# A change to a kernel

A Trainium2 kernel in raw Bass. Each change is traced through the code before it is run; then its result is given, and at the end why.

## The inputs

The reference program's inputs, by name, type and shape:

~~~text
x: float32 [64, 64, 128]
ctx_2048: float32 [64, 64, 256]
L0_xattn_w_qkv: float32 [384, 128]
L0_xattn_w_proj: float32 [128, 128]
L0_xattn_b_proj: float32 [128]
L0_ffn_router_w: float32 [8, 128]
L0_ffn_actor_w1: float32 [50, 128]
L0_ffn_actor_b1: float32 [50]
L0_ffn_actor_w2: float32 [6, 50]
L0_ffn_actor_b2: float32 [6]
L0_ffn_gate_w: float32 [8, 336, 128]
L0_ffn_up_w: float32 [8, 336, 128]
L0_ffn_down_w: float32 [8, 128, 336]
L1_xattn_Wq: float32 [128, 1024]
L1_xattn_Wkv: float32 [256, 2048]
L1_xattn_null_kv: float32 [2, 64]
L1_xattn_Wout: float32 [1024, 128]
L1_xattn_ln_scale: float32 [128]
L1_xattn_ln_bias: float32 [128]
L1_ffn_norm_weight: float32 [128]
L1_ffn_router_w: float32 [8, 128]
L1_ffn_sw1: float32 [128, 512]
L1_ffn_sb1: float32 [512]
L1_ffn_sw2: float32 [512, 128]
L1_ffn_sb2: float32 [128]
L1_ffn_ew1: float32 [8, 128, 512]
L1_ffn_eb1: float32 [8, 512]
L1_ffn_ew2: float32 [8, 512, 128]
L1_ffn_eb2: float32 [8, 128]
~~~

## The kernel

This version passes the check below. Parts that the changes do not touch are left out, as marked.

~~~python
from contextlib import ExitStack, contextmanager
from itertools import product
import numpy as np
import concourse.bass as bass
from concourse import mybir
F32 = mybir.dt.float32
F32R = mybir.dt.float32r
ALU = mybir.AluOpType
ACT = mybir.ActivationFunctionType
AX = mybir.AxisListType
P = 128
B, N, C = 64, 64, 128
UNITS = B * N // P
GROUP = 4
GROUPS = UNITS // GROUP
ROUTED = 5
COLS = GROUP * P
H = 16
PAIRS = H // 2
D0, D1 = 8, 64
KEYS0 = 2 * N
FOUR = 4
BAND = FOUR * D0
E = 8
HIDDEN0 = 336
CHUNKS = E * HIDDEN0 // P
# ... lines 27 to 30 left out
ROW = C + 2
REGION = B * N
TILE = 512
# ... lines 34 to 49 left out
class Earlier:
    def __init__(self):
        self.sems, self.held = [], ExitStack()
# ... lines 53 to 55 left out
    def replace(self, sems, held):
        self.held.close()
        self.sems, self.held = sems, held
@contextmanager
def stage(nc, earlier):
    with ExitStack() as ctx:
        taken, held = [], ExitStack()
        ctx.sem = lambda name: taken.append(held.enter_context(nc.semaphore(name))) or taken[-1]
# ... lines 64 to 67 left out
class Mark:
    def __init__(self, ctx, nc, name, per=1):
        self.sem, self.per = ctx.sem(name), per
# ... lines 71 to 74 left out
class At:
    def __init__(self, k, j, lag, width):
        m = j - lag
        self.u, self.half = width * k + m, width // 2 * k + m // 2
        self.slot, self.slot4 = m % 2, m % 4
def pipeline(units, depth, step, width=2):
    for t in range(units + depth):
        step(lambda lag, t=t: At(t // width, t % width, lag, width), lambda lag, t=t: 0 <= t - lag < units)
def finish_stats(nc, ctx, tag, stats, mean, rstd, rms):
# ... lines 84 to 112 left out
        dve.reciprocal(rstd[:, :], root[:, :]).then_inc(ready, 1)
    def scalar(act):
# ... lines 115 to 122 stand in the diff
        def ps(name, shape):
            return ctx.enter_context(nc.psum_tensor("a_" + name, shape, F32))
        def sem(name):
            return ctx.sem("a_" + name)
# ... lines 127 to 141 left out
        prob = sb("prob", [P, 2, PAIRS, KEYS0])
        probT = sb("probT", [P, 2, PAIRS, P])
        recip = sb("recip", [P, 2, PAIRS])
        raw = sb("raw", [P, 2, 2, P])
# ... lines 146 to 151 stand in the diff
        y_ps = in_ps[:, 3, :]
        out_ps = ps("out_ps", [P, 2, 2, P])
        raw_ps = out_ps[:, 0, :, :]
# ... lines 155 to 160 stand in the diff
        v_in = [sem(f"v_in{s}") for s in range(2)]
        xn_done, biased = mark("xn_done"), mark("biased")
# ... lines 163 to 167 left out
        raw_done, turned = mark("raw", 2), mark("turned", 2)
        pv_done, recip_done, o_done = mark("pv", 2), mark("recip", 2), mark("o", 2)
        oT_ps_done, oT_done, y_done, resid_done = mark("oT_ps"), mark("oT"), mark("y"), mark("resid")
        vec_stats, act_stats, stats_ready = finish_stats(nc, ctx, "a", stats, mean, rstd, False)
# ... lines 172 to 177 stand in the diff
            for s in range(4):
                n = UNITS // 4
# ... lines 180 to 182 left out
            for dst, src in ((wqkv[:, :, :], w_qkvT), (wproj[:, :, :], w_projT), (bias_bc[:, :], b_proj),
                             (ident[:, :], consts["ident"]), (headmask[:, :], consts["headmask"])):
                sp.dma_start(dst, src).then_inc(loaded, 16)
            def step(at, on):
                if on(0):
# ... lines 188 to 191 left out
                    sp.wait_ge(cv_done.sem, cv_done.at(a.u - 2))
# ... lines 193 to 198 stand in the diff
            sp.wait_ge(filled, 16 * (UNITS + 1))
        @block.gpsimd
# ... lines 201 to 210 stand in the diff
                u = at(0).u
                slot, slot4 = at(0).slot, at(0).slot4
                pool.wait_ge(v_in[slot], at(0).half * 16 + 16)
# ... lines 214 to 216 left out
                for b in range(2):
                    last = pool.tensor_copy(head_values(vx[:, slot4, b, :, :]),
                                            cv[:, slot, :].rearrange("p (h d) -> p h d", h=H))
                last.then_inc(cv_done.sem, 1)
# ... lines 221 to 226 stand in the diff
                    last = pool.tensor_tensor(
                        qx[:, slot, b, :, :],
                        qT[:, slot, b * N:(b + 1) * N].unsqueeze(1).to_broadcast([P, FOUR, N]),
                        headmask[:, :].unsqueeze(2).to_broadcast([P, FOUR, N]), ALU.mult)
# ... lines 231 to 233 left out
        def _(act):
# ... lines 235 to 246 left out
            def copy_raw(a, b):
                act.wait_ge(pv_done.sem, pv_done.at(a.u, b + 1))
                act.wait_ge(turned.sem, turned.at(a.u - 1, b + 1))
                act.activation(raw[:, b, :, :], raw_ps, ACT.Copy).then_inc(raw_done.sem, 1)
# ... lines 251 to 296 left out
        def _(pe):
# ... lines 298 to 302 left out
            def scores(a):
                pe.wait_ge(qx_done.sem, qx_done.at(a.u))
                pe.wait_ge(qkv_out.sem, qkv_out.at(a.u))
                pe.wait_ge(k_in[a.slot], a.half * 16 + 16)
                pe.wait_ge(sub_done.sem, sub_done.at(a.u - 1))
                for b, t, i in product(range(2), range(2), range(FOUR)):
                    rows = slice(i * BAND, (i + 1) * BAND)
# ... lines 310 to 333 left out
            def turn_x(a, old):
# ... lines 335 to 337 left out
                pe.transpose(in_ps[:, 0, :], xn[:, a.slot, :], ident[:, :]).then_inc(xnT_ps_done.sem, 1)
            def turn_outputs(a, new):
# ... lines 340 to 343 left out
                pe.transpose(y_ps, o[:, :, :, :].rearrange("p b r d -> p (b r d)"), ident[:, :]).then_inc(oT_ps_done.sem, 1)
# ... lines 345 to 387 left out
        def _(dve):
# ... lines 389 to 398 left out
            def shift(a, b):
# ... lines 400 to 405 left out
                dve.tensor_tensor(prob[:, b, :, :].rearrange("p (i t) k -> p i t k", t=2), score_ps[:, :, b, :, :],
                                  by_band(top[:, b, :]).unsqueeze(3).to_broadcast([P, FOUR, 2, KEYS0]),
                                  ALU.subtract).then_inc(sub_done.sem, 1)
# ... lines 409 to 417 left out
            def step(at, on):
                if on(0):
                    a = at(0)
                    dve.wait_ge(xnT_ps_done.sem, xnT_ps_done.at(a.u - 2))
                    dve.tensor_scalar(xn[:, a.slot, :], x[:, bass.ds(a.u, 1), :].rearrange("p a f -> p (a f)"),
                                      mean[:, bass.ds(a.u, 1)], rstd[:, bass.ds(a.u, 1)],
                                      ALU.subtract, ALU.mult).then_inc(xn_done.sem, 1)
# ... lines 425 to 442 left out
class Tally:
    AHEAD = 8
    def __init__(self, ctx, name):
        self.sem = ctx.sem(name)
# ... lines 447 to 450 left out
class Routing:
    def __init__(self, nc, ctx):
        def sb(name, shape, dt=F32):
            return ctx.enter_context(nc.sbuf_tensor("route_" + name, shape, dt))
        self.sums = sb("sums", [P, 2, P], F32R)
        self.before = sb("before", [P, E, E])
        self.first_row = sb("first_row", [P, E])
        self.ids = sb("ids", [P, 2, UNITS])
        self.in_group = sb("in_group", [P, E])
        self.seen = sb("seen", [P, E], F32R)
        self.dest = sb("dest", [P, 2, GROUP], mybir.dt.int32)
        self.pay = sb("pay", [P, 2, GROUP, ROW])
class SplitWeights:
    def __init__(self, nc, ctx, tag, jobs, nth, raw=None):
        self.jobs, self.slots, self.nth = jobs, 3, nth
        widest = max(src.shape[1] for _, _, src in jobs)
        self.raw = (ctx.enter_context(nc.sbuf_tensor(f"{tag}_raw", [P, self.slots, widest], F32)) if raw is None
                    else raw[:, 0:self.slots * widest].rearrange("p (s n) -> p s n", n=widest))
        self.landed = [ctx.sem(f"{tag}_w_landed{s}") for s in range(self.slots)]
        self.hi_made = ctx.sem(f"{tag}_w_hi")
        self.pool_split, self.dve_split = ctx.sem(f"{tag}_w_pool"), ctx.sem(f"{tag}_w_dve")
    def source(self, i):
        rows, n = self.jobs[i][2].shape
        return self.raw[0:rows, i % self.slots, 0:n]
    def wait(self, eng, n):
        by_pool = n // self.nth
        if by_pool:
            eng.wait_ge(self.pool_split, by_pool)
        eng.wait_ge(self.dve_split, n - by_pool)
    def sync(self, sp, first, last):
        for i in range(first, last):
            if i >= self.slots:
                self.wait(sp, i - self.slots + 1)
            sp.dma_start(self.source(i), self.jobs[i][2]).then_inc(self.landed[i % self.slots], 16)
    def scalar(self, act, first, last):
        for i in range(first, last):
            act.wait_ge(self.landed[i % self.slots], 16 * (i // self.slots + 1))
            act.activation(self.jobs[i][0], self.source(i), ACT.Copy).then_inc(self.hi_made, 1)
    def rest(self, eng, first, last, is_pool):
        for i in range(first, last):
            if (i % self.nth == self.nth - 1) == is_pool:
                hi, lo, _ = self.jobs[i]
                eng.wait_ge(self.hi_made, i + 1)
                eng.tensor_tensor(lo, self.source(i), hi.bitcast(F32), ALU.subtract
                                  ).then_inc(self.pool_split if is_pool else self.dve_split, 1)
    def share(self, s, steps):
        n = len(self.jobs)
        return n * s // steps, n * (s + 1) // steps
def pieces(hi, lo, src, most=1024):
# ... lines 500 to 506 stand in the diff
    MATS = 2
# ... lines 508 to 514 left out
    START = 26
# ... lines 516 to 529 left out
    with stage(nc, earlier) as ctx:
        def sb(name, shape, dt=F32):
            return ctx.enter_context(nc.sbuf_tensor(tag + name, shape, dt))
        def ps(name, shape):
            return ctx.enter_context(nc.psum_tensor(tag + name, shape, F32))
        def sem(name):
# ... lines 536 to 544 stand in the diff
        x_hi, x_lo = (sb(f"x_{n}", [P, 2, COLS], F32R) for n in ("hi", "lo"))
        uw = sb("uw", [P, 2, COLS])
        h = sb("h", [P, HF, COLS])
        h_hi, h_lo = (sb(f"h_{n}", [P, HS, COLS], F32R) for n in ("hi", "lo"))
# ... lines 549 to 553 left out
        gt, ge = sb("gt", [P, GROUP, E, E]), sb("ge", [P, GROUP, E, E])
        rank = sb("rank", [P, GROUP, E])
# ... lines 556 to 564 stand in the diff
                 (kcode[:, :], a["kcode"]), (before[:, :, :], a["before"]))
        zg_ps, zu_ps = ps("zg", [P, ZG, COLS]), ps("zu", [P, ZU, COLS])
# ... lines 567 to 574 left out
        r_step = sem("r_step")
        gate_done, up_done, sg_done, weighed = (tally(n) for n in ("gate", "up", "sg", "weighed"))
# ... lines 577 to 600 stand in the diff
            g, rest = divmod(n - offset, S)
            return g if rest == 0 and 0 <= g < GROUPS else None
# ... lines 603 to 608 left out
            return gm[:, mixed_tiles.index(i), :]
        @block.sync
# ... lines 611 to 617 stand in the diff
                sp.wait_ge(scT_done.sem, scT_done.at(g + 1))
                sp.dma_start(gates[g, :, :], scT[:, g % 2, :]).then_inc(stored, 16)
                sp.wait_ge(stored, 16 * (g + 1))
                for i in range(len(gate_tiles)):
                    if i in whole_tiles:
                        n = whole_tiles.index(i)
                        free = last_use[whole_tiles[(n - WS) % E]] + 1
                        if n >= WS:
                            sp.wait_ge(weighed.sem, weighed.at(g * S + free))
                        elif g:
                            sp.wait_ge(weighed.sem, weighed.at((g - 1) * S + free))
                        from_dram(gw[:, n % WS, :], g, gate_tiles[i]).then_inc(gw_in[n % WS], 16)
                    else:
                        n, s = mixed_tiles.index(i), last_use[i]
                        if g:
                            sp.wait_ge(weighed.sem, weighed.at((g - 1) * S + s + 1))
                        row = 0
# ... lines 635 to 646 stand in the diff
                    pool.wait_ge(down_done.sem, down_done.at(m + 1 - HS))
                    pool.tensor_tensor(h_lo[:, m % HS, :], h[:, m % HF, :], h_hi[:, m % HS, :].bitcast(F32), ALU.subtract
                                       ).then_inc(lo_done.sem, 1)
        @block.scalar
        def _(act):
            for m in (xn_done, xhi_done, gelu_done, exp_done, scT_done, sg_done, hi_done, copied):
# ... lines 653 to 660 stand in the diff
                    act.wait_ge(fin_ps_done.sem, fin_ps_done.at(g - 1))
                    act.activation(yT[:, g % 2, :], y_ps[:, :], ACT.Copy).then_inc(copied.sem, 1)
# ... lines 663 to 680 left out
                if g is not None:
                    act.wait_ge(xT_ps_done.sem, xT_ps_done.at(g + 1))
                    act.wait_ge(up_done.sem, up_done.at((g - 1) * S if g else 0))
# ... lines 684 to 693 left out
                if g is not None:
                    act.wait_ge(scT_ps_done.sem, scT_ps_done.at(g + 1))
                    act.wait_ge(weighed.sem, weighed.at((g - 1) * S if g else 0))
                    act.activation(scT[:, g % 2, :], t_ps[0:E, :], ACT.Copy).then_inc(scT_done.sem, 1)
        @block.tensor
        def _(pe):
# ... lines 700 to 703 left out
            def three(dst, hi, lo, m_hi, m_lo, start=True, stop=True):
                pe.matmul(dst, hi, m_hi, start=start, stop=False)
                pe.matmul(dst, hi, m_lo, start=False, stop=False)
                return pe.matmul(dst, lo, m_hi, start=False, stop=stop)
            def up(n):
# ... lines 709 to 716 stand in the diff
                pe.wait_ge(weighed.sem, weighed.at(n + 1 - ZU))
                three(zu_ps[:, n % ZU, :], w_hi[:, 1, s, :], w_lo[:, 1, s, :], x_hi[:, g % 2, :], x_lo[:, g % 2, :]
                      ).then_inc(up_done.sem, 1)
            def down(n):
# ... lines 721 to 724 left out
                three(y_ps[:, :], wd_hi[:, s, :], wd_lo[:, s, :], h_hi[:, n % HS, :], h_lo[:, n % HS, :],
                      s == 0, s == S - 1).then_inc(down_done.sem, 1)
            for n in ticks:
                g = due(n, hook["xT"])
                if g is not None:
                    pe.wait_ge(xn_done.sem, xn_done.at(g + 1))
                    pe.wait_ge(scT_done.sem, scT_done.at(g))
                    for i in range(GROUP):
                        m = pe.transpose(t_ps[:, i * P:(i + 1) * P], xn[:, i, :], ident[:, :])
# ... lines 734 to 740 stand in the diff
                    for i in range(GROUP):
                        pe.matmul(logit_ps[:, i, :, :], x_of(x_hi, i), rw[:, :, :], start=True, stop=False)
                        m = pe.matmul(logit_ps[:, i, 0, :], x_of(x_lo, i), rw[:, 0, :], start=False, stop=True)
# ... lines 744 to 780 left out
        def _(dve):
# ... lines 782 to 792 left out
            wide = lambda t: t.unsqueeze(2).to_broadcast([P, GROUP, E])
# ... lines 794 to 798 left out
            def softmax(g):
# ... lines 800 to 806 left out
                dve.tensor_tensor(probs[:, :, :], probs[:, :, :], wide(red[:, :]), ALU.subtract).then_inc(soft_done.sem, 1)
# ... lines 808 to 851 left out
            def gated(n):
                dve.wait_ge(weighed.sem, weighed.at(n + 1))
                dve.wait_ge(sg_done.sem, sg_done.at(n + 1))
                dve.wait_ge(hi_done.sem, hi_done.at(n + 1 - HF))
# ... lines 856 to 863 stand in the diff
                g = due(n, hook["x_lo"])
                if g is not None:
                    dve.wait_ge(xhi_done.sem, xhi_done.at(g + 1))
                    dve.wait_ge(up_done.sem, up_done.at((g - 1) * S if g else 0))
                    dve.tensor_tensor(x_lo[:, g % 2, :], t_ps[:, :], x_hi[:, g % 2, :].bitcast(F32),
                                      ALU.subtract).then_inc(xlo_done.sem, 1)
# ... lines 870 to 886 left out
                if g is not None:
# ... lines 888 to 894 stand in the diff
        def ps(name, shape):
            return ctx.enter_context(nc.psum_tensor("c_" + name, shape, F32))
        def sem(name):
            return ctx.sem("c_" + name)
        def tally(name):
            return Tally(ctx, "c_" + name)
        def split(name, shape):
            return sb(name + "_hi", shape, F32R), sb(name + "_lo", shape, F32R)
        CC = 2
# ... lines 904 to 912 stand in the diff
        nv_hi, nv_lo = split("nv", [P, P])
# ... lines 914 to 929 left out
        zero = sb("zero", [P, 1])
        work = sb("work", [P, 2 * E * C])
        prod = work[:, :].rearrange("p (s e c) -> p s e c", s=2, e=E)
        rw = sb("rw", [P, E, C])
# ... lines 934 to 937 left out
        raw, logit, expo = (sb(n, [P, GROUP, E]) for n in ("raw", "logit", "expo"))
# ... lines 939 to 945 left out
        dest, pay = route.dest, route.pay
# ... lines 947 to 956 left out
        loaded, zeroed, shifted, negated = sem("loaded"), sem("zeroed"), sem("shifted"), sem("negated")
# ... lines 958 to 970 left out
        y_step = sem("y_step")
# ... lines 972 to 986 stand in the diff
                  (sums_raw, a["sums"].rearrange("p n f -> p (n f)")), (route.before[:, :, :], a["before"]),
                  (route.first_row[:, :], a["first_row"]), (route.ids[:, :, :], a["ids"]))
        tables_in, rw_made, rw_summed, r_step, scattered = (sem(n) for n in ("tables_in", "rw_made", "rw_summed", "r_step",
                                                                             "scattered"))
        r_var_done, r_root_done, r_scaled = tally("r_var"), tally("r_root"), tally("r_scaled")
# ... lines 992 to 998 stand in the diff
        head_rows = (slice(0, N), slice(N, P))
        def is_unit(w):
            return 0 <= w < UNITS
        def group_at(n, after):
            g, odd = divmod(n - after - 10, GROUP)
# ... lines 1004 to 1013 left out
        def _(sp):
            def context(p):
# ... lines 1016 to 1028 stand in the diff
                sp.dma_start(dst, src).then_inc(tables_in, 16)
            for p in range(4, UNITS // 2):
                context(p)
        @block.gpsimd
        def _(pool):
            for m in (hi_c, lo_c, scaled, y_scaled, multiplied, compared):
                m.credit(pool)
            pool.memset(zero[:, :], 0.0).then_inc(zeroed, 1)
            pool.wait_ge(zeroed, 1)
            def split_context(w):
                if is_unit(w):
                    p, cols = w // 2, slice(w % 2 * P, (w % 2 + 1) * P)
# ... lines 1041 to 1043 left out
                    pool.tensor_tensor(c_hi[:, p % 2, :, cols], craw[:, p % 2, :, cols],
                                       zero[:, 0:1].unsqueeze(2).to_broadcast([P, CC, P]), ALU.subtract).then_inc(hi_c.sem, 1)
                    pool.wait_ge(hi_c.sem, hi_c.at(w + 1))
                    pool.tensor_tensor(c_lo[:, p % 2, :, cols], craw[:, p % 2, :, cols],
                                       c_hi[:, p % 2, :, cols].bitcast(F32), ALU.subtract).then_inc(lo_c.sem, 1)
            def scale(w, i):
                if is_unit(w):
                    r = slice(i * QUADS, (i + 1) * QUADS)
                    half = prob[:, w % 2, r, :, :].rearrange("p r b k -> p (r b) k")
                    pool.wait_ge(inverted.sem, inverted.at(w + 1))
                    pool.tensor_tensor(half, half, recip[:, w % 2, r, :].rearrange("p r b -> p (r b)").unsqueeze(2)
                                       .to_broadcast([P, PAIRS, N]), ALU.mult).then_inc(scaled.sem, 1)
            def scale_y(w):
                if is_unit(w) and w % GROUP == GROUP - 1:
                    g = w // GROUP
                    y = y_sb[:, g % 2, :, :]
                    wide = lambda t: t[:, :].unsqueeze(1).to_broadcast([P, GROUP, C])
                    pool.wait_ge(loaded, 16 * len(small))
                    pool.wait_ge(y_normed.sem, y_normed.at(g + 1))
                    pool.tensor_tensor(y, y, wide(ln_w), ALU.mult).then_inc(y_scaled.sem, 1)
                    pool.wait_ge(y_scaled.sem, y_scaled.at(2 * g + 1))
                    pool.tensor_tensor(y, y, wide(ln_b), ALU.add).then_inc(y_scaled.sem, 1)
# ... lines 1066 to 1070 left out
            def compare(g):
# ... lines 1072 to 1075 left out
                pool.tensor_tensor(ge[:, :, :, :], by_j, by_e, ALU.subtract).then_inc(compared.sem, 1)
            def scatter(g, lo, hi):
                pool.wait_ge(dest_done.sem, dest_done.at(g + 1))
                pool.wait_ge(filled.sem, filled.at(g + 1))
                for i in range(lo, hi):
                    u, n = divmod(i, 2)
                    pool.indirect_dma_start(dest_rows, bass.IndirectOffsetOnAxis(ap=dest[:, n, u:u + 1], axis=0),
                                            pay[:, n, u, :], None).then_inc(scattered, 16)
            def route_on_pool(n):
                if n == 0:
# ... lines 1086 to 1088 left out
                    pool.tensor_tensor(route.sums[:, :, :].rearrange("p n f -> p (n f)"), sums_raw,
                                       zero[:, 0:1].to_broadcast([P, 2 * P]), ALU.subtract).then_inc(rw_made, 1)
                    pool.wait_ge(rw_made, 2)
                    weights.wait(pool, len(jobs))
# ... lines 1093 to 1113 left out
        def _(act):
# ... lines 1115 to 1124 left out
            def x_upper(w):
                if is_unit(w):
                    p, cols = w // 2, slice(w % 2 * P, (w % 2 + 1) * P)
                    act.wait_ge(turned_x.sem, turned_x.at(w + 1))
                    act.wait_ge(q_made.sem, q_made.at(max(4 * p - 4, 0)))
                    act.activation(x_hi[:, p % 2, cols], xT_ps[:, 0, :], ACT.Copy).then_inc(hi_x.sem, 1)
            def queries_out(u, i):
                if is_qk(u):
# ... lines 1133 to 1135 left out
                    act.activation(qx[:, p % 2, r:r + 2, :].rearrange("p r t -> p (r t)"), p_ps[:, i, :], ACT.Copy,
                                   scale=float(D1) ** -0.5).then_inc(q_out.sem, 1)
# ... lines 1138 to 1222 left out
        def _(pe):
# ... lines 1224 to 1230 left out
            def turn_x(w):
                if is_unit(w):
# ... lines 1233 to 1235 left out
                    pe.transpose(xT_ps[:, 0, :], xn[:, w % 4, :], ident[:, :]).then_inc(turned_x.sem, 1)
# ... lines 1237 to 1244 stand in the diff
                        pe.wait_ge(k_out.sem, k_out.at(q_count(u - 1, i)))
                    for n in range(2):
                        m = three(p_ps[:, i, n * PAIR:(n + 1) * PAIR], wq_hi[:, r0 + n, :], wq_lo[:, r0 + n, :],
                                  x_hi[:, p % 2, :], x_lo[:, p % 2, :])
                    m.then_inc(q_made.sem, 1)
# ... lines 1250 to 1257 stand in the diff
                        for cc in range(CC):
                            m = three(p_ps[:, i, n * PAIR:(n + 1) * PAIR], wk_hi[:, cc, r0 + n, :], wk_lo[:, cc, r0 + n, :],
                                      c_hi[:, p % 2, cc, :], c_lo[:, p % 2, cc, :], cc == 0, cc == CC - 1)
                    m.then_inc(k_made.sem, 1)
            def values_in(u, i):
# ... lines 1263 to 1270 stand in the diff
                        pe.wait_ge(v_out.sem, v_out.at(v_count(u - 1, i)))
                    for cc in range(CC):
                        m = three(p_ps[:, i, :], c_hi[:, p % 2, cc, cols], c_lo[:, p % 2, cc, cols],
                                  wv_hi[:, cc, i * 512:(i + 1) * 512], wv_lo[:, cc, i * 512:(i + 1) * 512],
                                  cc == 0, cc == CC - 1)
                    m.then_inc(v_made.sem, 1)
            def scores(w):
                if is_unit(w):
# ... lines 1279 to 1282 left out
                    for r in range(PAIRS):
                        for b in range(2):
                            for par in range(2):
                                rows, at = head_rows[par], w % 2 * P + b * N
# ... lines 1287 to 1317 left out
            def project(w):
                if w == -2:
                    weights.wait(pe, len(jobs))
# ... lines 1321 to 1325 left out
                if is_unit(w) and w % 2 == 0:
# ... lines 1327 to 1329 left out
                    cols = lambda t, r: t[:, p % 2, r, :, :, :].rearrange("p w b q -> p (w b q)")
# ... lines 1331 to 1368 left out
        def _(dve):
# ... lines 1370 to 1377 left out
            def x_lower(w):
                if is_unit(w):
                    p, cols = w // 2, slice(w % 2 * P, (w % 2 + 1) * P)
                    dve.wait_ge(hi_x.sem, hi_x.at(w + 1))
                    dve.tensor_tensor(x_lo[:, p % 2, cols], xT_ps[:, 0, :], x_hi[:, p % 2, cols].bitcast(F32),
                                      ALU.subtract).then_inc(lo_x.sem, 1)
# ... lines 1384 to 1401 left out
            def subtract(w):
# ... lines 1403 to 1600 left out
def sorted_experts(nc, earlier, x, stats, ident, a, rows, planes, out, route):
# ... lines 1602 to 1607 left out
    LEAD = 1
    START = LEAD + 1
# ... lines 1610 to 1612 left out
    PAY, XN = 3, 3
    W = 2 * CH * P
    with stage(nc, earlier) as ctx:
        def sb(name, shape, dt=F32):
            return ctx.enter_context(nc.sbuf_tensor(tag + name, shape, dt))
        def ps(name, shape):
            return ctx.enter_context(nc.psum_tensor(tag + name, shape, F32))
        def sem(name):
            return ctx.sem(tag + name)
# ... lines 1622 to 1626 left out
        rw = sb("rw", [P, 2, E], F32R)
        sums, before, first_row, ids, in_group, seen = (route.sums, route.before, route.first_row, route.ids, route.in_group,
                                                        route.seen)
# ... lines 1630 to 1634 left out
        own = sb("pay", [P, PAY - 1, 2, GROUP, ROW])
        pay = [own[:, s, :, :, :] for s in range(PAY - 1)] + [route.pay[:, :, :, :]]
        x_hi, x_lo = (sb(f"x_{n}", [P, XS, COLS], F32R) for n in ("hi", "lo"))
        h = sb("h", [P, HF, COLS])
        h_hi, h_lo = (sb(f"h_{n}", [P, HS, COLS], F32R) for n in ("hi", "lo"))
# ... lines 1640 to 1692 left out
        jobs = pieces(rw[:, 0, :], rw[:, 1, :], a["d_rw"])
        PREP_JOBS = len(jobs)
        half = W // 2
# ... lines 1696 to 1698 left out
        weights = SplitWeights(nc, ctx, tag + "sw", jobs, 3)
# ... lines 1700 to 1741 left out
        def _(sp):
# ... lines 1743 to 1801 left out
        def _(pool):
# ... lines 1803 to 1830 left out
        def _(act):
# ... lines 1832 to 1879 left out
        def _(pe):
# ... lines 1881 to 1966 left out
        def _(dve):
# ... lines 1968 to 2038 left out
            def tile_map():
                n = TILES - E
                wide = lambda t: t[:, :].unsqueeze(1).to_broadcast([1, n, E])
# ... lines 2042 to 2060 left out
            def step(k, c):
# ... lines 2062 to 2071 left out
                if 0 <= q < CH * JOBS:
                    dve.wait_ge(hi_done.sem, hi_done.at(q + 1))
                    dve.wait_ge(down_done.sem, down_done.at(q + 1 - HS))
                    dve.tensor_tensor(h_lo[:, q % HS, :], h[:, q % HF, :], h_hi[:, q % HS, :].bitcast(F32),
                                      ALU.subtract).then_inc(lo_done.sem, 1)
# ... lines 2077 to 2119 left out
            for g in range(GROUPS):
                tiles = x[:, g * GROUP:(g + 1) * GROUP, :]
                dve.wait_ge(fetched[g % PAY], 32 * (g // PAY + 1))
                for n in range(2):
                    dve.tensor_tensor(tiles, tiles, pay[g % PAY][:, n, :, 0:C], ALU.add).then_inc(summed.sem, 1)
                    if n == 0:
                        dve.wait_ge(summed.sem, summed.at(2 * g + 1))
def program(nc, a, rows, gates, planes, out):
    with ExitStack() as ctx:
        earlier = Earlier()
        x = ctx.enter_context(nc.sbuf_tensor("x_resid", [P, UNITS, C], F32))
# ... lines 2131 to 2141 stand in the diff
            def _(sp):
                earlier.clear(sp)
        earlier.replace([], ExitStack())
def layout(inp):
# ... lines 2146 to 2199 left out
    d["headmask"] = np.tile(np.repeat(np.eye(FOUR, dtype=np.float32), D0, axis=0), (FOUR, 1))
    return {k: np.ascontiguousarray(v) for k, v in d.items()}
def kernel(**inputs):
# ... lines 2203 to 2208 left out
    rows = nc.dram_tensor("rows_dram", (E * REGION + TILE, ROW), F32, kind="Internal").ap()
    gates = nc.dram_tensor("gates_dram", (GROUPS, E, COLS), F32, kind="Internal").ap()
# ... lines 2211 to 2215 left out
~~~

## The check

Each version is built for the chip and then run in the instruction-level simulator with its race detector on. The run must end, and the outputs must be finite and agree with the reference within bounds. A version can fail by a data race, a semaphore race, a deadlock, NaN or inf, wrong values, a read of memory that it has not written, or a refusal by the build. The simulator fills memory that was never written with NaN and refuses most reads of bytes that still belong to an earlier tile. The race detector takes semaphore waits and drains, with what follows from them, as order. Queue order serves between TensorE's matmuls and transposes, except in the row-tile case below; on another engine it does not order a compute instruction's write after an earlier compute instruction's read, whatever the distance. It also counts as data races, when nothing orders them, two engines on one PSUM bank and 32-partition quadrant, reads included; two matmuls from different row tiles of one tiling mode into one bank and quadrant; and two Pool instructions in which different Q7 cores both read or both write the same 16 partitions, the cores being counted from each operand's start partition. A wait on an engine's compute instruction covers its earlier compute instructions. Most reads of SBUF or PSUM bytes last written under another tensor's name are refused, padding included.

## Change 1, to the kernel above

~~~diff
--- before.py
+++ after.py
@@ -115,8 +115,27 @@
         act.wait_ge(asked, 1)
         act.activation(root[:, :], tmp[:, 0, :], ACT.Sqrt).then_inc(rooted, 1)
     return vector, scalar, ready
+class ExpertWeights:
+    PIECE = CHUNKS * P * 3 // 8
+    SLOTS = 4
+    def __init__(self, nc, ctx, a):
+        def split(name, shape):
+            return [ctx.enter_context(nc.sbuf_tensor(f"b_{name}_{n}", shape, F32R)) for n in ("hi", "lo")]
+        self.w_hi, self.w_lo = split("w", [P, 2, CHUNKS, P])
+        self.wd_hi, self.wd_lo = split("wd", [P, CHUNKS, C])
+        self.aw_hi, self.aw_lo = split("aw", [P, P])
+        self.rw = ctx.enter_context(nc.sbuf_tensor("b_rw", [P, 2, E], F32R))
+        flat = lambda t: t.rearrange("p s c -> p (s c)")
+        wide = CHUNKS * P
+        jobs = []
+        for m in range(2):
+            jobs += pieces(flat(self.w_hi[:, m, :, :]), flat(self.w_lo[:, m, :, :]), a["b_w"][m], wide // 3)
+        jobs += pieces(flat(self.wd_hi[:, :, :]), flat(self.wd_lo[:, :, :]), a["b_wd"], wide // 3)
+        jobs += pieces(self.rw[:, 0, :], self.rw[:, 1, :], a["b_rw"]) + pieces(self.aw_hi[:, :], self.aw_lo[:, :], a["b_aw1T"])
+        self.jobs = jobs
+        self.widest = wide // 3
 def attention0(nc, earlier, x, stats, ident, headmask, x_in, w_qkvT, w_projT, b_proj, ctx_kT, ctx_v, consts,
-               rows):
+               rows, coming):
     with stage(nc, earlier) as ctx:
         def sb(name, shape, dt=F32):
             return ctx.enter_context(nc.sbuf_tensor("a_" + name, shape, dt))
@@ -146,6 +165,8 @@
         o = sb("o", [P, 2, PAIRS, D0])
         oT = sb("oT", [P, P])
         blank = sb("blank", [P, 4 * ROW])
+        raw_w = sb("raw_w", [P, coming.SLOTS, coming.widest])
+        zero = sb("zero", [P, 1])
         score_ps = ps("score_ps", [P, FOUR, 2, 2, KEYS0])
         probT_ps = ps("probT_ps", [P, PAIRS, P])
         in_ps = ps("in_ps", [P, 4, P])
@@ -155,6 +176,8 @@
         o_ps = out_ps[:, 1, :, :].rearrange("p g (t c) -> p (g t) c", t=4)
         loaded, first_stats, zeroed, y_begun = sem("loaded"), sem("first_stats"), sem("zeroed"), sem("y_begun")
         values_begun = sem("values_begun")
+        w_landed = [sem(f"w_landed{s}") for s in range(coming.SLOTS)]
+        w_hi_made, w_lo_made = sem("w_hi_made"), sem("w_lo_made")
         blanked, filled = sem("blanked"), sem("filled")
         x_loaded = [sem(f"x_loaded{s}") for s in range(4)]
         k_in = [sem(f"k_in{s}") for s in range(2)]
@@ -172,6 +195,10 @@
         def head_values(t, r=slice(0, P)):
             return t[r, :, 0:D0]
         DEPTH = 4
+        AFTER = 4
+        def raw_of(i):
+            src = coming.jobs[i][2]
+            return raw_w[0:src.shape[0], i % coming.SLOTS, 0:src.shape[1]]
         block = ctx.block()
         @block.sync
         def _(sp):
@@ -193,6 +220,11 @@
                     sp.dma_start(cv[:, a.slot, :], ctx_v[:, bass.ds(a.u * P, P)]).then_inc(v_in[a.slot], 16)
                     some = rows[bass.ds(a.u * (8 * P), 8 * P), :].rearrange("(p n r) f -> p n (r f)", p=P, r=4)
                     sp.dma_start(some, blank[:, :].unsqueeze(1).to_broadcast([P, 2, 4 * ROW])).then_inc(filled, 16)
+                    i, odd = divmod(a.u - 1, 2)
+                    if not odd and 0 <= i < len(coming.jobs):
+                        if i >= coming.SLOTS:
+                            sp.wait_ge(w_lo_made, i - coming.SLOTS + 1)
+                        sp.dma_start(raw_of(i), coming.jobs[i][2]).then_inc(w_landed[i % coming.SLOTS], 16)
             sp.wait_ge(blanked, 1)
             pipeline(UNITS, DEPTH, step, 4)
             sp.dma_start(rows[E * REGION:, :].rearrange("(p r) f -> p (r f)", p=P), blank[:, :]).then_inc(filled, 16)
@@ -201,10 +233,22 @@
         def _(pool):
             for m in (biased, qx_done, cv_done):
                 m.credit(pool)
+            pool.memset(zero[:, :], 0.0)
             pool.memset(blank[:, :], 0.0).then_inc(blanked, 1)
             pool.memset(vx[:, :, :, :, :].rearrange("p s b h c -> p (s b h c)"), 1.0).then_inc(zeroed, 1)
             pool.wait_ge(loaded, 5 * 16)
             pool.wait_ge(zeroed, 1)
+            def split(u):
+                i, low = divmod(u - AFTER, 2)
+                if 0 <= i < len(coming.jobs):
+                    hi, lo, src = coming.jobs[i]
+                    if low:
+                        pool.wait_ge(w_hi_made, i + 1)
+                        pool.tensor_tensor(lo, raw_of(i), hi.bitcast(F32), ALU.subtract).then_inc(w_lo_made, 1)
+                    else:
+                        pool.wait_ge(w_landed[i % coming.SLOTS], 16 * (i // coming.SLOTS + 1))
+                        pool.tensor_tensor(hi, raw_of(i), zero[0:src.shape[0], 0:1].to_broadcast(list(src.shape)), ALU.subtract
+                                           ).then_inc(w_hi_made, 1)
             def step(at, on):
                 if not on(0):
                     return
@@ -221,6 +265,7 @@
                 pool.wait_ge(xn_done.sem, xn_done.at(u))
                 xu = x[:, bass.ds(u, 1), :].rearrange("p a f -> p (a f)")
                 pool.tensor_tensor(xu, xu, bias_bc[:, :], ALU.add).then_inc(biased.sem, 1)
+                split(u)
                 pool.wait_ge(qkv_out.sem, qkv_out.at(u, 3))
                 pool.wait_ge(scores_done.sem, scores_done.at(u - 2))
                 for b in range(2):
@@ -500,7 +545,7 @@
     n = src.shape[1]
     return [(hi[:, i:min(i + most, n)], lo[:, i:min(i + most, n)], src[:, i:min(i + most, n)])
             for i in range(0, n, most)]
-def experts(nc, earlier, x, stats, ident, a, gates):
+def experts(nc, earlier, x, stats, ident, a, gates, held, coming):
     tag = "b_"
     S = CHUNKS
     PLAN = chunk_plan()
@@ -536,9 +581,7 @@
             return ctx.sem(tag + name)
         def tally(name):
             return Tally(ctx, tag + name)
-        w_hi, w_lo = (sb(f"w_{n}", [P, MATS, S, P], F32R) for n in ("hi", "lo"))
-        wd_hi, wd_lo = (sb(f"wd_{n}", [P, S, C], F32R) for n in ("hi", "lo"))
-        rw = sb("rw", [P, 2, E], F32R)
+        w_hi, w_lo, wd_hi, wd_lo, rw = held.w_hi, held.w_lo, held.wd_hi, held.wd_lo, held.rw
         before = sb("before", [P, E, E])
         mean, rstd, shift = sb("mean", [P, UNITS]), sb("rstd", [P, UNITS]), sb("shift", [P, UNITS])
         xn = sb("xn", [P, GROUP, C])
@@ -556,9 +599,10 @@
         mask = sb("mask", [P, GROUP, E])
         score = sb("score", [P, GROUP, E])
         scT = sb("scT", [E, 2, COLS])
-        aw_hi, aw_lo = (sb(f"aw_{n}", [P, P], F32R) for n in ("hi", "lo"))
+        aw_hi, aw_lo = held.aw_hi, held.aw_lo
         ab1, aw2, ab2 = sb("ab1", [AH, 1]), sb("aw2", [AH, KMAX]), sb("ab2", [P, KMAX])
         kcode = sb("kcode", [P, KMAX])
+        zero, zeroed = sb("zero", [P, 1]), sem("zeroed")
         ah = sb("ah", [AH, COLS])
         al, amax = sb("al", [P, GROUP, KMAX]), sb("amax", [P, GROUP])
         small = ((ab1[:, :], a["b_ab1"]), (aw2[:, :], a["b_aw2T"]), (ab2[:, :], a["b_ab2"]),
@@ -577,24 +621,11 @@
         h_done, hi_done, lo_done, down_done = (tally(n) for n in ("h", "hi", "lo", "down"))
         copied, fin_ps_done, resid_done = tally("copied"), tally("fin_ps"), tally("resid")
         stored = sem("stored")
+        c_landed = [sem(f"c_landed{s}") for s in range(2)]
+        c_hi_made, c_lo_made = sem("c_hi_made"), sem("c_lo_made")
         gw_in = [sem(f"gw_in{i}") for i in range(WS)]
         gm_in = [sem(f"gm_in{i}") for i in range(len(mixed_tiles))]
         vec_stats, act_stats, stats_ready = finish_stats(nc, ctx, tag + "s", stats, mean, rstd, False)
-        jobs = pieces(rw[:, 0, :], rw[:, 1, :], a[tag + "rw"])
-        jobs += pieces(aw_hi[:, :], aw_lo[:, :], a["b_aw1T"])
-        PREP_JOBS = len(jobs)
-        flat = lambda t, m: t[:, m, :, :].rearrange("p s r -> p (s r)")
-        down_flat = lambda t: t[:, :, :].rearrange("p s c -> p (s c)")
-        for q in range(3):
-            cols = slice(q * S * P // 3, (q + 1) * S * P // 3)
-            for m in range(MATS):
-                jobs += pieces(flat(w_hi, m)[:, cols], flat(w_lo, m)[:, cols], a[tag + "w"][m][:, cols])
-            jobs += pieces(down_flat(wd_hi)[:, cols], down_flat(wd_lo)[:, cols], a[tag + "wd"][:, cols])
-        weights = SplitWeights(nc, ctx, tag + "sw", jobs, 3)
-        split_at = {-START: (0, PREP_JOBS)}
-        for i in range(PREP_JOBS, len(jobs)):
-            q, r = divmod(i - PREP_JOBS, 3)
-            split_at[(-19, -13, -7)[q] + r] = (i, i + 1)
         block = ctx.block()
         ticks = range(-START, TOTAL + FINISH - S + 5)
         def due(n, offset):
@@ -611,7 +642,6 @@
         def _(sp):
             for dst, src in small:
                 sp.dma_start(dst, src).then_inc(loaded, 16)
-            weights.sync(sp, 0, len(jobs))
             def from_dram(dst, g, e):
                 return sp.dma_start(dst, gates[g:g + 1, e, :].to_broadcast([dst.shape[0], COLS]))
             for g in range(GROUPS):
@@ -635,12 +665,34 @@
                         for e, _, count in PLAN[s]:
                             from_dram(gm[row:row + count, n, :], g, e).then_inc(gm_in[n], 16)
                             row += count
+                for i in range(2 * g, 2 * g + 2):
+                    if i < len(coming.jobs):
+                        if i >= 2:
+                            sp.wait_ge(c_lo_made, 2 * (i - 1))
+                        sp.dma_start(coming.raw[:, i % 2, :], coming.jobs[i][2]).then_inc(c_landed[i % 2], 16)
         @block.gpsimd
         def _(pool):
             lo_done.credit(pool)
+            pool.memset(zero[:, :], 0.0).then_inc(zeroed, 1)
+            pool.wait_ge(zeroed, 1)
+            def split(n):
+                g, rest = divmod(n - S, S)
+                q, odd = divmod(rest % 10, 2)
+                piece = 2 * g + rest // 10
+                if 0 <= piece < len(coming.jobs) and rest < 20 and not odd and q < 4:
+                    low, half = divmod(q, 2)
+                    hi, lo, _ = coming.jobs[piece]
+                    cols = slice(half * coming.PIECE, (half + 1) * coming.PIECE)
+                    src = coming.raw[:, piece % 2, cols]
+                    if low:
+                        pool.wait_ge(c_hi_made, 2 * piece + half + 1)
+                        pool.tensor_tensor(lo[:, cols], src, hi[:, cols].bitcast(F32), ALU.subtract).then_inc(c_lo_made, 1)
+                    else:
+                        pool.wait_ge(c_landed[piece % 2], 16 * (piece // 2 + 1))
+                        pool.tensor_tensor(hi[:, cols], src, zero[:, 0:1].to_broadcast([P, coming.PIECE]), ALU.subtract
+                                           ).then_inc(c_hi_made, 1)
             for n in ticks:
-                if n in split_at:
-                    weights.rest(pool, *split_at[n], True)
+                split(n)
                 m = n - 1
                 if 0 <= m < TOTAL:
                     pool.wait_ge(hi_done.sem, hi_done.at(m + 1))
@@ -653,8 +705,6 @@
                 m.credit(act)
             act_stats(act)
             for n in ticks:
-                if n in split_at:
-                    weights.scalar(act, *split_at[n])
                 g = due(n, READ)
                 if g is not None:
                     act.wait_ge(down_done.sem, down_done.at((g + 1) * S))
@@ -709,8 +759,6 @@
                 g, s = divmod(n, S)
                 if s == 0:
                     pe.wait_ge(xlo_done.sem, xlo_done.at(g + 1))
-                if n < S and s % (S // 3) == 0:
-                    weights.wait(pe, PREP_JOBS + (len(jobs) - PREP_JOBS) // 3 * (s // (S // 3) + 1))
                 pe.wait_ge(h_done.sem, h_done.at(n + 1 - ZG))
                 three(zg_ps[:, n % ZG, :], w_hi[:, 0, s, :], w_lo[:, 0, s, :], x_hi[:, g % 2, :], x_lo[:, g % 2, :]
                       ).then_inc(gate_done.sem, 1)
@@ -734,7 +782,6 @@
                     m.then_inc(xT_ps_done.sem, 1)
                 g = due(n, hook["router"])
                 if g is not None:
-                    weights.wait(pe, PREP_JOBS)
                     pe.wait_ge(xlo_done.sem, xlo_done.at(g + 1))
                     pe.wait_ge(al_done.sem, al_done.at(g))
                     x_of = lambda t, i: t[:, g % 2, i * P:(i + 1) * P]
@@ -856,8 +903,6 @@
                 dve.wait_ge(lo_done.sem, lo_done.at(n + 1 - HF))
                 dve.tensor_tensor(h[:, n % HF, :], zg_ps[:, n % ZG, :], uw[:, n % 2, :], ALU.mult).then_inc(h_done.sem, 1)
             for n in ticks:
-                if n in split_at:
-                    weights.rest(dve, *split_at[n], False)
                 if 0 <= n < TOTAL:
                     weigh(n)
                     gated(n)
@@ -888,7 +933,22 @@
                     dve.wait_ge(resid_done.sem, resid_done.at(g + 1))
                     for i in range(GROUP):
                         dve.bn_stats(stats[:, g * GROUP + i, :], x[:, g * GROUP + i, :])
-def attention1(nc, earlier, x, stats, ident, a, route, dest_rows):
+class ProjectionWeights:
+    PIECE = 256
+    def __init__(self, nc, ctx, a, raw):
+        def split(name, shape):
+            return [ctx.enter_context(nc.sbuf_tensor(f"c_{name}_{n}", shape, F32R)) for n in ("hi", "lo")]
+        self.wq_hi, self.wq_lo = split("wq", [P, PAIRS, P])
+        self.wk_hi, self.wk_lo = split("wk", [P, 2, PAIRS, P])
+        self.wv_hi, self.wv_lo = split("wv", [P, 2, H * D1])
+        flat = lambda t: t.rearrange("p r c -> p (r c)")
+        self.jobs = pieces(flat(self.wq_hi[:, :, :]), flat(self.wq_lo[:, :, :]), a["c_wq"], 2 * self.PIECE)
+        for cc in range(2):
+            self.jobs += pieces(flat(self.wk_hi[:, cc, :, :]), flat(self.wk_lo[:, cc, :, :]), a["c_wk"][cc], 2 * self.PIECE)
+        for cc in range(2):
+            self.jobs += pieces(self.wv_hi[:, cc, :], self.wv_lo[:, cc, :], a["c_wv"][cc], 2 * self.PIECE)
+        self.raw = raw[:, 0:4 * self.PIECE].rearrange("p (s n) -> p s n", s=2)
+def attention1(nc, earlier, x, stats, ident, a, route, dest_rows, held):
     with stage(nc, earlier) as ctx:
         def sb(name, shape, dt=F32):
             return ctx.enter_context(nc.sbuf_tensor("c_" + name, shape, dt))
@@ -904,9 +964,7 @@
         INNER = H * D1
         PAIR = 2 * P
         QUADS = PAIRS // 2
-        wq_hi, wq_lo = split("wq", [P, PAIRS, P])
-        wk_hi, wk_lo = split("wk", [P, CC, PAIRS, P])
-        wv_hi, wv_lo = split("wv", [P, CC, INNER])
+        wq_hi, wq_lo, wk_hi, wk_lo, wv_hi, wv_lo = held.wq_hi, held.wq_lo, held.wk_hi, held.wk_lo, held.wv_hi, held.wv_lo
         wo_hi, wo_lo = split("wo", [P, PAIRS, C])
         ln_w, ln_b = sb("ln_w", [P, C]), sb("ln_b", [P, C])
         nk, less_nk, nv = sb("nk", [P, 1]), sb("less_nk", [P, 1]), sb("nv", [P, D1])
@@ -972,15 +1030,7 @@
         var_done, root_done, y_normed, y_scaled, added_up = (tally(n) for n in ("var", "root", "y_normed", "y_scaled", "resid"))
         vec_stats, act_stats, stats_ready = finish_stats(nc, ctx, "c_s", stats, mean, rstd, False)
         flat = lambda t: t.rearrange("p r c -> p (r c)")
-        jobs = pieces(flat(wq_hi[:, :, :]), flat(wq_lo[:, :, :]), a["c_wq"], 512)
-        WQ = len(jobs)
-        for cc in range(CC):
-            jobs += pieces(flat(wk_hi[:, cc, :, :]), flat(wk_lo[:, cc, :, :]), a["c_wk"][cc], 512)
-        WK = len(jobs)
-        for cc in range(CC):
-            jobs += pieces(wv_hi[:, cc, :], wv_lo[:, cc, :], a["c_wv"][cc], 512)
-        WV = len(jobs)
-        jobs += pieces(flat(wo_hi[:, :, :]), flat(wo_lo[:, :, :]), a["c_wo"], 512)
+        jobs = pieces(flat(wo_hi[:, :, :]), flat(wo_lo[:, :, :]), a["c_wo"], 512)
         jobs += pieces(nv_hi[:, :], nv_lo[:, :], a["c_nv_wide"])
         weights = SplitWeights(nc, ctx, "c_sw", jobs, 2, work)
         tables = ((rw[:, :, :], a["d_rw_wide"]), (norm_wide, a["d_norm_wide"]),
@@ -992,7 +1042,7 @@
         multiplied, reduced, logit_done, expo_done = (tally(n) for n in ("multiplied", "reduced", "logit", "expo"))
         prob_done, compared, masked, pos_done = (tally(n) for n in ("prob", "compared", "masked", "pos"))
         pos_taken, filled, dest_done = (tally(n) for n in ("pos_taken", "filled", "dest"))
-        split_at = {-4: (0, WK), -3: (WK, WV), -2: (WV, len(jobs))}
+        split_at = {-3: (0, 2), -2: (2, len(jobs))}
         block = ctx.block()
         ticks = range(-6, UNITS + 8)
         LAST_Q = 2 * UNITS
@@ -1016,13 +1066,11 @@
                 if p >= 2:
                     sp.wait_ge(lo_c.sem, lo_c.at(2 * p - 2))
                 sp.dma_start(craw[:, p % 2, :, :], a["c_ctxT"][:, :, p * PAIR:(p + 1) * PAIR]).then_inc(c_in[p % 2], 16)
-            weights.sync(sp, 0, 3)
             context(0)
             for dst, src in small:
                 sp.dma_start(dst, src).then_inc(loaded, 16)
-            weights.sync(sp, 3, WK)
             context(1)
-            weights.sync(sp, WK, len(jobs))
+            weights.sync(sp, 0, len(jobs))
             for p in range(2, 4):
                 context(p)
             for dst, src in tables:
@@ -1237,8 +1285,6 @@
             def queries(u, i):
                 if is_qk(u):
                     p, r0 = u // 2 + 1, u % 2 * QUADS + 2 * i
-                    if u == -2:
-                        weights.wait(pe, WQ)
                     pe.wait_ge(lo_x.sem, lo_x.at(2 * p + 2))
                     pe.wait_ge(v_out.sem, v_out.at(v_count(u - 1, i)))
                     if u == -1:
@@ -1250,8 +1296,6 @@
             def keys(u, i):
                 if is_qk(u):
                     p, r0 = u // 2 + 1, u % 2 * QUADS + 2 * i
-                    if u == -2:
-                        weights.wait(pe, WK)
                     pe.wait_ge(lo_c.sem, lo_c.at(2 * p + 2))
                     pe.wait_ge(q_out.sem, q_out.at(q_count(u, i)))
                     for n in range(2):
@@ -1263,8 +1307,6 @@
                 if is_v(u):
                     w = u + 1
                     p, cols = w // 2, slice(w % 2 * P, (w % 2 + 1) * P)
-                    if u == -1:
-                        weights.wait(pe, WV)
                     pe.wait_ge(lo_c.sem, lo_c.at(w + 1))
                     pe.wait_ge(k_out.sem, k_out.at(min(q_count(u, i), LAST_Q)))
                     if not is_qk(u):
@@ -2131,11 +2173,15 @@
         stats = ctx.enter_context(nc.sbuf_tensor("x_stats", [P, UNITS, 6], F32))
         ident = ctx.enter_context(nc.sbuf_tensor("identity", [P, P], F32))
         headmask = ctx.enter_context(nc.sbuf_tensor("headmask", [P, FOUR], F32))
-        attention0(nc, earlier, x, stats, ident, headmask, a["x"], a["a_wqkvT"], a["a_wprojT"], a["a_bproj"],
-                   a["a_ctx_kT"], a["a_ctx_v"], a, rows)
-        experts(nc, earlier, x, stats, ident, a, gates)
         route = Routing(nc, ctx)
-        attention1(nc, earlier, x, stats, ident, a, route, rows)
+        with ExitStack() as last_two:
+            projections = ProjectionWeights(nc, last_two, a, route.pay[:, :, :, :].rearrange("p n u f -> p (n u f)"))
+            with ExitStack() as first_two:
+                units = ExpertWeights(nc, first_two, a)
+                attention0(nc, earlier, x, stats, ident, headmask, a["x"], a["a_wqkvT"], a["a_wprojT"], a["a_bproj"],
+                           a["a_ctx_kT"], a["a_ctx_v"], a, rows, units)
+                experts(nc, earlier, x, stats, ident, a, gates, units, projections)
+            attention1(nc, earlier, x, stats, ident, a, route, rows, projections)
         sorted_experts(nc, earlier, x, stats, ident, a, rows, planes, out, route)
         with nc.Block() as block:
             @block.sync
~~~

### Trace

1. Hunks in order.
   - New `ExpertWeights`: tensors `b_w`, `b_wd`, `b_aw` (hi and lo), `b_rw`, and a job list.
   - `attention0`: tensors `raw_w`, `zero`; semaphores `w_landed[4]`, `w_hi_made`, `w_lo_made`; a load in the sync step, `split(u)` in the Pool step.
   - `experts`: tensors come from `held`; its own `SplitWeights` and waits go; `c_landed[2]`, `c_hi_made`, `c_lo_made`, `zero`, `zeroed` are added, with loads per group and a Pool `split(n)`.
   - New `ProjectionWeights`: `c_wq`, `c_wk`, `c_wv`, raw staging inside `route.pay`.
   - `attention1`: jobs shrink to wo and nv, `split_at` shrinks, three PE waits go.
   - `program`: `Routing` is made first and two nested stacks hold the weights.

2. Job counts. `CHUNKS` = 8·336/128 = 21, `wide` = 2688, piece 896. w gives 6 jobs, wd 3, rw 1 and aw 1, so 11. Projections: wq 1024/512 = 2, wk 4, wv 4, so 10. Columns covered equal those of the removed code (q thirds of 896). The unused `PIECE` of 1008 in `ExpertWeights` has no reader in the printed lines; `experts` uses `coming.PIECE` = 256.

3. Attention0 loads. `divmod(a.u - 1, 2)`: job 0 at u=1, job 4 at u=9, job 10 at u=21. Pool `divmod(u - 4, 2)`: job 0 hi at u=4, lo at u=5; job 10 at u=24 and 25, below 32. Every job is reached.
   Is a raw slot overwritten early? Job 4 takes slot 0 after `w_lo_made` >= 1, the lo of job 0. That lo is later than the hi on Pool, and a wait covers earlier instructions, so both readers are done. Job 10 needs 7, the lo of job 6 in slot 2, which is 10 % 4.
   Landing waits: slot 0 is 16 for job 0, 32 for job 4, 48 for job 8. Two loads of one slot are never in flight together, so no partial counts mix.

4. Can attention0 stall? Sync at u=21 needs the Pool lo of u=17, and it already waits `cv_done.at(a.u - 2)`, a copy made in Pool step 19. Pool at u=4 needs a load issued at sync u=1. Each arrow points to an earlier step, so no cycle.

5. Is `zero` in attention0 ordered before its reads, having no increment? The later `vx` memset carries `.then_inc(zeroed, 1)`, and Pool does `pool.wait_ge(zeroed, 1)` before any step. That wait covers the earlier memset as well. The Trainium skill's GPSIMD reference demands a wait between Pool instructions whose cores differ; here all start at partition 0 and the wait exists anyway. hi to lo is ordered by `w_hi_made` >= i+1.

6. Operand legality. Pool `tensor_tensor` with F32R output, F32 inputs and a broadcast zero column is the form already used for `c_hi` and `route.sums`. All operands are SBUF. The lo reads `hi.bitcast(F32)`, the form in `SplitWeights.rest`. Shapes: `[rows, n]` on all three.

7. Removed waits in `experts`. PE no longer waits for weights. Who orders its reads of `b_w_lo`? In attention0, PE `scores` for u=31 waits `qx_done.at(31)`; that Pool instruction follows the last `split` at u=25. The PE wait thus covers all 22 weight writes before `experts` begins on PE. `b_rw` and `b_aw` are jobs 9 and 10, covered likewise. The remaining PE waits of `up` are in place: `xlo_done` for the data operands, `h_done` and `weighed` for the `zg_ps` and `zu_ps` slots that it overwrites.

8. `experts` Pool split. S=21. n=21..: g=0, rest 0 and 2 make hi halves of piece 0, rest 4 and 6 the lo halves, rest 10..16 piece 1. Middle: n=63, piece 4. Last: g=4, n=105 to 121, pieces 8 and 9. For n<21, g is negative and piece is at most -1, except rest=20, which `rest < 20` excludes.
   Counters: lo of piece p half h waits `c_hi_made` >= 2p+h+1. Sync for piece i waits `c_lo_made` >= 2(i-1), both halves of piece i-2: 2 for i=2, 16 for i=9. Right slot, i % 2.

9. Deadlock here? Pool at n=21 waits piece 0, issued after all gate loads of g=0. The latest of those waits `weighed` at `free`, at most 21. `weigh(20)` follows `gated(19)` on DVE, which needs `lo_done.at(20 - HF)`; Pool has by then done m up to 19. No dependence on m=20.
   At the end of g=1 sync blocks for `c_lo_made` >= 4, produced at Pool n=37. Pool up to 37 needs only group-1 chunks, whose gates are already issued. Group 2 gates then go out before chunk 42 needs them. At the end of g=2, the need is 8, at n=58, again inside that group. It only delays.

10. `route.pay` as staging. It holds 2·4·130 = 1040 floats; 1024 are used as two slots of 512. DMA writes and Pool reads are under that tensor's own name. Its next use is in attention1; Pool reads ended at n=121 with much Pool work after, and the printed payload uses wait `filled`. Lines writing `pay` there are left out.

11. Attention1. PE reads of wq, wk, wv: `down` in `experts` must wait on `lo_done` (wait lines left out), which follow the last split at n=121. Remaining jobs: 2 + 1 = 3; none of the three loads waits. `work[:, 0:1536]` is still the staging. `split_at` runs jobs 0 and 1 at -3 and job 2 at -2, the tick that finished them before `project(-2)`. DVE takes 0 and 2, Pool takes 1; `wait(…, 3)` asks 1 and 2, matching. Where `norm_wide` and `sums_raw` lie is left out.

12. Space, per partition. Persistent x, stats, ident, headmask: 17680. Route 5824. Projections 8192+16384+16384 = 40960. Experts 43008+21504+1024+64 = 65600. Together 130064 B, about 127 KiB of some 208. Attention0 adds 14336 for `raw_w`; its printed tensors are tens of KiB. `experts` drops its raw staging of 10752. The total of hidden tensors cannot be formed, but about 80 KiB remain. The stacks nest last-in first-out, and `first_two` closes before attention1.

13. Weighing. No fault was followed to failure. The riskiest new access is the PE reading expert weights with no wait of its own; `pe.wait_ge(qx_done.sem, qx_done.at(a.u))` at unit 31 closes it. Residual doubt lies in unseen space and in the placement of attention1's tables. The forecast is that the check will pass.

Verdict before the run: it passes the check (chance of passing: 77 in 100).

### Result

The version passed the check. It also gave the right result on a Trainium2 chip.

## Why change 1 passed

A near version deadlocked:

~~~text
DeadlockException: Deadlock detected!
simulate(): machine quiescent with 43 timeline(s) still parked — deadlock:
  core 0 I-10510: parked on SemWait { wait: SyncWait { sync_type: semaphore, id: 174, ant_name: Some("b_lo"), wait_mode: sem_ge_imm, wait_value: Some(30), wait_reg: None }, receive_overhead_ns: 7 }
  core 0 I-5910: parked on SemWait { wait: SyncWait { sync_type: semaphore, id: 171, ant_name: Some("b_weighed"), wait_mode: sem_ge_imm, wait_value: Some(34), wait_reg: None }, receive_overhead_ns: 0 }
[cut]
~~~

From that version to this one:

~~~diff
--- before.py
+++ after.py
@@ -666,6 +666,6 @@
                             from_dram(gm[row:row + count, n, :], g, e).then_inc(gm_in[n], 16)
                             row += count
-                for i in range(2 * g - 2, 2 * g):
-                    if 0 <= i < len(coming.jobs):
+                for i in range(2 * g, 2 * g + 2):
+                    if i < len(coming.jobs):
                         if i >= 2:
                             sp.wait_ge(c_lo_made, 2 * (i - 1))
@@ -677,7 +677,8 @@
             pool.wait_ge(zeroed, 1)
             def split(n):
-                piece, rest = divmod(n - S - 1, 10)
-                q, odd = divmod(rest, 2)
-                if 0 <= piece < len(coming.jobs) and not odd and q < 4:
+                g, rest = divmod(n - S, S)
+                q, odd = divmod(rest % 10, 2)
+                piece = 2 * g + rest // 10
+                if 0 <= piece < len(coming.jobs) and rest < 20 and not odd and q < 4:
                     low, half = divmod(q, 2)
                     hi, lo, _ = coming.jobs[piece]
~~~

The place most likely to break is the cycle sync, Pool, DVE, sync in `experts`. Sync loads the coming pieces after each group's gate loads, and Pool waits `c_landed` ahead of the `h_lo` subtractions that DVE needs before later chunks are weighed.

In the near version, `range(2 * g - 2, 2 * g)` put piece 0 behind the gate loads of g=1, while `divmod(n - S - 1, 10)` made Pool wait for it at n=22, before the lo of chunk 21. The message has a wait on `b_lo` at 30 and one on `b_weighed` at 34. If `Tally.at` adds `AHEAD = 8` (its body is left out), these are counts 22 and 26: the lo of chunk 21, and the weighing of chunk 25 in group 1. Pool's own wait is cut from the message; likely it is the one on `c_landed`.

Now `range(2 * g, 2 * g + 2)` sends pieces 0 and 1 after the gates of g=0, which need at most 21 weighed chunks. `weigh(20)` follows `gated(19)`, which needs `lo_done.at(20 - HF)`, and Pool has made 20 lows before `split(21)`. `piece = 2 * g + rest // 10`, whose `g` counts from n=21, makes Pool split the two pieces queued after group g's gates within the 21 ticks of the next group's chunks. The rule comes from the code: a load queued behind gate waits must not be needed by work those waits depend on.

The trace in hindsight. The forecast was right. Step 9 decided it: it took the gate waits of g=0 before the Pool wait at n=21, then the refills at n=37 and n=58, and those counts recompute. Step 11 rested on the left-out waits of `down` for the order of the projection weights, and step 10 on left-out writers of `pay`. Step 12 could not form the full space total; the build and the pass settle that doubt, and the simulator pass settles the placement of the tables for this check. Step 13 named the PE weight reads as the riskiest place, while the near version broke in the loop of step 9.

To carry over. When weight loads for a later stage are queued on an engine behind loads that wait on compute progress, check that the consumer's first wait on them does not come before work that this progress needs, at the first group and at each refill.
